# A change to a kernel

A Trainium2 kernel in raw Bass. Each change is traced through the code before it is run; then its result is given, and at the end why.

## The inputs

From the reference program:

~~~python
kernel_name = 'mk_gnn_ffn_d2_gnn_r16_b8f389'
~~~

The reference program's inputs, by name, type and shape:

~~~text
x: float32 [3125, 256]
src: int32 [100000]
dst: int32 [100000]
edge_weight: float32 [100000]
L0_gnn_weight: float32 [5, 256, 256]
L0_gnn_w_ih: float32 [768, 256]
L0_gnn_w_hh: float32 [768, 256]
L0_gnn_b_ih: float32 [768]
L0_gnn_b_hh: float32 [768]
L0_ffn_W1: float32 [256, 1024]
L0_ffn_b1: float32 [1024]
L0_ffn_Wg: float32 [1024, 8]
L0_ffn_bg: float32 [8]
L0_ffn_Wd: float32 [8, 1024, 256]
L0_ffn_bd: float32 [8, 256]
L1_gnn_W: float32 [8, 256, 32]
L1_gnn_a: float32 [8, 160]
L1_ffn_gate_w: float32 [256, 16]
L1_ffn_gate_b: float32 [16]
L1_ffn_w1: float32 [16, 256, 512]
L1_ffn_b1: float32 [16, 512]
L1_ffn_w2: float32 [16, 512, 256]
L1_ffn_b2: float32 [16, 256]
L1_ffn_gamma: float32 [256]
L1_ffn_beta: float32 [256]
~~~

## The kernel

This version passes the check below. Parts that the changes do not touch are left out, as marked.

~~~python
import numpy as np
import concourse.bass as bass
from concourse import mybir
from contextlib import ExitStack
F32 = mybir.dt.float32
I32 = mybir.dt.int32
BF = mybir.dt.bfloat16
ALU = mybir.AluOpType
ACT = mybir.ActivationFunctionType
AX = mybir.AxisListType.X
AXY = mybir.AxisListType.XY
N = 3125
NB = 25
# ... lines 14 to 25 left out
NG = 7
# ... lines 27 to 31 left out
MEMW = 53200
# ... lines 33 to 36 left out
class Arena:
    def __init__(self, mem):
        self.mem = mem
        self.top = 0
    def mk(self, *dims, dt=F32):
# ... lines 42 to 47 left out
        assert self.top <= MEMW, self.top * 4
        v = self.mem[:, o:o + words]
# ... lines 50 to 60 left out
        self.sem = sem
        self.n = 0
    def mark(self, ins):
        ins.then_inc(self.sem, 1)
        self.n += 1
        return self.n
def bc(ap, shape):
    return ap.broadcast_to(shape)
def rows_of(b):
    return TAIL if b == NB - 1 else 128
def block_at(o):
    return NB - 1 - o
# ... lines 73 to 75 left out
    at = (o % 4) * 128
# ... lines 77 to 82 left out
    for sem, value in ends:
        engine.wait_ge(sem, value)
HEAD = "const bf edges0 edges1 table zeros zeroed0 zeroed1 tails"
NZEROED = NG * 8
def head_sync(q, a, cn, eds, zt, s, ADS, r, ro):
    for h, m in enumerate(eds):
# ... lines 89 to 92 left out
        if h == 0:
            for dst, name in ((cn.cst[:, :, :], "c_sq"), (cn.pairs, "c_pairs"), (cn.pidx, "c_pidx"),
                              (cn.tailc, "c_tail"), (cn.epsc, "c_eps"), (cn.trash, "c_trash")):
                q.dma_start(dst, a[name]).then_inc(s["const"].sem, 16)
    for h, m in enumerate(eds):
        q.dma_start(m.sgn.rearrange("p l c -> p (l c)").bitcast(mybir.dt.uint16),
                    spread(a[f"c_sgn1_{h}"].rearrange("l c -> (l c)"))).then_inc(s["table"].sem, 16)
    q.dma_start(cn.sgn.rearrange("p l c -> p (l c)"),
                spread(a["c_sgn"].rearrange("l c -> (l c)"))).then_inc(s["table"].sem, 16)
    for l in range(5):
        q.dma_start(r.wts[:, 2 * l:2 * l + 2, :], a["weightT"][l].rearrange("(k p) n -> p k n", p=128)).then_inc(ro["wt"].sem, 16)
    q.dma_start(r.wih[:, :, :], a["w_ihT"].rearrange("(k p) n -> p k n", p=128)).then_inc(ro["wt"].sem, 16)
    q.wait_ge(*s["zeros"](1))
    q.wait_ge(*s["edges0"](64))
    q.wait_ge(*s["edges1"](64))
    q.wait_ge(*s["table"](48))
# ... lines 109 to 113 left out
def head_vector(v, cn, s, hbuf):
    v.memset(hbuf[0][:, 24, :], 0.0).then_inc(s["tails"].sem, 1)
    v.wait_ge(*s["const"](96))
    v.tensor_copy(cn.identb, cn.ident).then_inc(s["bf"].sem, 1)
def head_gpsimd(g, zt, s):
    g.memset(zt, 0.0).then_inc(s["zeros"].sem, 1)
# ... lines 120 to 158 left out
    out, at = [], 0
# ... lines 160 to 191 left out
        ins = v.tensor_tensor(dst, src, sign_of(m, where, level, j0, j1), ALU.mult)
    return ins
def into(t, PS, part, ident):
    src, (bank, rows, cols) = part
# ... lines 196 to 246 left out
def products_tensor(t, r, ro, PS, turn):
    for g in range(3 * turn, min(3 * turn + 3, PRODUCTS)):
        l, f, lo, hi, bank = product_of(g)
        t.wait_ge(*ro["wt"](96))
        if g >= 3:
            t.wait_ge(*ro["wi"](g - 2))
# ... lines 253 to 255 left out
        ins.then_inc(ro["wi_ps"].sem, 1)
def products_scalar(c, r, ro, PS, g):
    if g < PRODUCTS:
        l, f, lo, hi, bank = product_of(g)
        c.wait_ge(*ro["wi_ps"](g + 1))
        c.activation(r.products[l][:, f, lo:hi], PS[:, bank, 0:hi - lo], ACT.Copy).then_inc(ro["wi"].sem, 1)
def edges_tensor(t, m, s, PS, ident, r, ro):
    for i, (where, kind, block, n, turns, buf) in enumerate(weights_plan(m)):
# ... lines 264 to 267 left out
        for part in turn_parts(m, where, m.K[i % NK], 0):
            ins = into(t, PS, part, ident)
# ... lines 270 to 273 left out
        for part in turn_parts(m, where, m.W["T" if where == "toN" else "N"][buf], 2):
            ins = into(t, PS, part, ident)
        ins.then_inc(s["wt"].sem, 1)
        if where == "toT" and not m.second:
            products_tensor(t, r, ro, PS, turns // 2)
# ... lines 279 to 287 left out
def edges_scalar(c, m, loaded, s, PS, r, ro):
    c.wait_ge(*loaded)
    for where, kind, block, n, turns, buf in weights_plan(m):
# ... lines 291 to 304 left out
        if where == "T" and turns and block in (64, 16, 4) and not m.second:
            products_scalar(c, r, ro, PS, 3 * (turns // 2 - 1) + (64, 16, 4).index(block))
# ... lines 307 to 309 left out
        before = plan[i - NK + 2]
# ... lines 311 to 317 left out
    new, still = halves(m.K[(i + 1) % NK][0:P], C, kind, block)
# ... lines 319 to 323 left out
        ins = v.tensor_tensor(hi, a, b, ALU.max)
    for x, y in zip(alone, still):
        ins = v.tensor_copy(y, x)
# ... lines 327 to 344 left out
        ins = v.copy_predicated(o, bc(masks[0].unsqueeze(2), list(o.shape)), w[:, :, ::-1, :])
# ... lines 346 to 350 left out
def edges_vector(v, m, hd, loaded, s, st, PS):
# ... lines 352 to 369 left out
    for i in range(len(plan) + 2):
        if i < len(plan):
            if plan[i][0] == "toN" and plan[i][4] == 0:
                v.wait_ge(*hd["table"](48))
# ... lines 374 to 376 left out
SCATTER = "step first0 first1 scattered0 scattered1 held held_ps due"
# ... lines 378 to 397 left out
def cells_tensor(t, m, ed, s, es, PS, ident):
# ... lines 399 to 414 left out
    for part in turn_parts(ed, "toN", m.SX, 0):
        into(t, PS, part, ident)
    for part in turn_parts(ed, "toN", m.fa, 2):
        ins = into(t, PS, part, ident)
# ... lines 419 to 423 left out
def cells_vector(v, m, ed, cn, s, es, hd, st, PS, aidx):
# ... lines 425 to 464 left out
    v.wait_ge(*hd["const"](96))
# ... lines 466 to 490 left out
def due_memory(ar):
    m = Box()
    m.held = ar.mk(NG)
# ... lines 494 to 497 left out
def due_vector(v, m, cm, cn, s, PS):
    st = Steps(s["held"].sem)
    A, _, _ = PIECES[1]
    one = bc(cn.ones[0:A, 0:1], [A, 640])
    for p in range(NG):
        st.mark(v.scalar_tensor_tensor(cm.EQ[:, 0:640], cm.K, 512.0 * 4096 * (p + 1), one, ALU.is_lt, ALU.mult,
                                       accum_out=m.held[0:A, p:p + 1]))
# ... lines 505 to 514 left out
    for n in range(2):
        st.mark(v.tensor_scalar(m.held, m.f, 1.0 - n, None, ALU.add))
        v.wait_ge(st.sem, st.n)
        st.mark(v.tensor_copy(m.i, m.held))
# ... lines 519 to 521 left out
        st.mark(v.tensor_copy(m.held, m.h))
        v.wait_ge(st.sem, st.n)
        st.mark(v.tensor_scalar(m.held, m.held, 16.0 * CGRP, float(LANDED[1][n]), ALU.mult, ALU.min))
        v.wait_ge(st.sem, st.n)
        v.tensor_copy(m.due[n], m.held).then_inc(s["due"].sem, 1)
        v.wait_ge(*s["due"](n + 1))
def due_tensor(t, m, cn, s, PS):
    t.wait_ge(*s["held"](NG))
    A, _, _ = PIECES[1]
    t.matmul(PS[:, 4, 0:NG], lhsT=cn.ones[0:A, :], rhs=m.held[0:A, :], start=True,
             stop=True).then_inc(s["held_ps"].sem, 1)
LISTS = "step loaded counts counts_ps turned keys kt listed ends seg segs"
def lists_memory(ar):
    m = Box()
    m.A, m.J = 104, 8
    at = ar.top
# ... lines 538 to 559 left out
    assert beside + 2560 <= ar.top
    m.early = [ar.mem[:, at + 512 * k:at + 512 * k + 512] for k in range(4)]
    m.early += [ar.mem[:, beside + 512 * k:beside + 512 * k + 512] for k in range(5)]
# ... lines 563 to 607 left out
def lists_turn(t, m, s, PS, ident, turn):
# ... lines 609 to 614 left out
    parts = list(turn_parts(m, "toT" if back else "toN", m.K[i % 2], 0))
    for h in range(2):
        for src, (_, rows, cols) in parts[4 * h:4 * h + 4]:
# ... lines 618 to 623 left out
def lists_first(v, m, cn, s, st, PS):
    A, K = m.A, m.K
# ... lines 626 to 676 left out
    new, still = halves(m.K[(i + 1) % 2][0:P], C, kind, block)
    for (a, b), (lo, hi) in zip(old, new):
        v.tensor_tensor(lo, a, b, ALU.min)
        ins = v.tensor_tensor(hi, a, b, ALU.max)
    for x, y in zip(alone, still):
        ins = v.tensor_copy(y, x)
# ... lines 683 to 752 left out
    m.st, m.mv, m.sd, m.nb = ar.mk(NB, 6), ar.mk(NB, 2), ar.mk(NB), ar.mk(NB)
# ... lines 754 to 773 left out
def ln_scalar(c, m, s, dst, src, epsc):
    c.wait_ge(*s["ln_var"](NB))
    c.activation(m.sd, m.mv[:, :, 1], ACT.Sqrt, bias=epsc).then_inc(s["ln_sd"].sem, 1)
# ... lines 777 to 782 left out
LAST = NG - 1
# ... lines 784 to 790 left out
def first_items(q):
    return [range(20, 25), range(0, 20)] if q == LAST else in_items(0, NB)
# ... lines 793 to 798 left out
def planned():
    ring, gathers, parts, beside, behind = [], {}, [], {}, {}
# ... lines 801 to 803 left out
    def part(q, items, banks):
        parts.append(Part(q, items, banks, all(x.q != q for x in parts)))
        return len(parts) - 1
    f = 0
    for q in range(NG):
        at = []
        for k, outs in enumerate(first_items(q)):
            at.append(put(Item(0, q, outs, k, f)))
            f += 1
        gathers[0, q] = at
        if q:
            early = [(i, [o for o in ring[i].outs if o < 4 * q]) for i in at]
            beside[q] = part(q, [x for x in early if x[1]], (3, 7))
        jobs = BEHIND.get(q, ())
        behind[q] = []
        for e, (p, lo, hi) in enumerate(jobs):
            items = [(put(Item(0, p, outs, k)), list(outs)) for k, outs in enumerate(in_items(lo, hi))]
            behind[q].append(part(p, items, (3, 7) if (len(jobs) - 1 - e) % 2 == 0 else (0, 1)))
    for l in range(1, 5):
        for q in range(NG):
            gathers[l, q] = [put(Item(l, q, outs, k)) for k, outs in enumerate(in_items(24, 25) if l == 1 else in_items(0, NB))]
    return ring, gathers, parts, beside, behind
LOADS, GATHERS, PARTS_EARLY, BESIDE, BEHIND_OF = planned()
NPANELS = len(LOADS)
FIRSTS = [i for i, x in enumerate(LOADS) if x.f is not None]
EARLY_MORE = {max(GATHERS[0, q + 1][0] - 4, GATHERS[0, q][-1]): GATHERS[0, q + 1][0] for q in BEHIND}
def kept(i):
    return 16 * sum(k % NPAN == i % NPAN for k in FIRSTS if k <= i)
def used(l, q):
# ... lines 833 to 838 stand in the diff
    q.dma_start(dst[:, 0:24, :], src[0:3072, :].rearrange("(b p) d -> p b d", p=128)).then_inc(sem, 16)
    q.dma_start(dst[0:TAIL, 24, :], src[3072:N, :]).then_inc(sem, 16)
def rounds_sync(q, a, m, s, hd, ADS, lm, li, SEGD, du, ce, WID):
    q.wait_ge(*s["wi"](PRODUCTS))
    for l in range(1, 5):
        q.dma_start(WID[l - 1], m.products[l].rearrange("p f n -> p (f n)")).then_inc(s["wi_out"].sem, 16)
    q.wait_ge(*s["wi_out"](64))
    q.wait_ge(*hd["tails"](1))
    load_rows(q, m.hbuf[0], a["x"], s["x"].sem)
    q.dma_start(m.whh[:, :, :], a["w_hhT"].rearrange("(k p) n -> p k n", p=128)).then_inc(s["w"].sem, 16)
    q.dma_start(m.brz, spread(a["b_ih"][0:512])).then_inc(s["w"].sem, 16)
    q.dma_start(m.bt, spread(a["b_hh"][0:512])).then_inc(s["w"].sem, 16)
    q.dma_start(m.bin_, spread(a["b_ih"][512:768])).then_inc(s["w"].sem, 16)
    q.dma_start(m.bhn, spread(a["b_hh"][512:768])).then_inc(s["w"].sem, 16)
    of_first, of_second = (AD[0:ASIZE, :].rearrange("(q p n) o -> q p (n o)", q=NG, p=128) for AD in ADS)
    def sides(matrix, dst, i):
        x = LOADS[i]
        w, n = cols_of(x.q), len(x.outs)
        b = block_at(x.outs[-1])
        src = matrix[x.q, :, b * 512:(b + n) * 512]
        if w == slice(0, 512):
            return src, dst.rearrange("p a b -> p (a b)")[:, 0:n * 512]
        return src.rearrange("p (a b) -> p a b", a=n)[:, :, w], sub_panel(dst, x)
    def panel(i):
        src, dst = sides(of_first, m.pan[i % NPAN], i)
# ... lines 864 to 874 left out
    def products(l):
        q.dma_start(m.WI[l % 2].rearrange("p f n -> p (f n)"), WID[l - 1]).then_inc(s["wi_in"].sem, 16)
# ... lines 877 to 882 left out
    q.wait_ge(*s["ht"](NB))
    q.wait_ge(*s["brz"](1))
    for i in range(2):
        more(i)
    for i, x in enumerate(LOADS):
# ... lines 888 to 895 left out
        if x.l in (1, 2, 3) and x.k == 0 and x.q == 3:
            q.wait_ge(*s["nn_ps"](NB * x.l))
# ... lines 898 to 918 left out
def rounds_tensor_first(t, m, s, PS, ident):
    for b in range(NB):
        t.wait_ge(*ln_ready(s, b))
        if b >= 2:
            t.wait_ge(*s["ht"](b - 1))
# ... lines 924 to 926 left out
def rounds_tensor(t, m, cn, s, PS, lm, li):
    ident = cn.ident
    t.wait_ge(*s["ht"](NB))
    t.wait_ge(*s["w"](80))
    issued = 0
    for q in range(NG):
        rounds_first(t, m, s, PS, q, issued, ident)
        if q and q < LAST:
            issued += 1
        rounds_panel(t, m, s, PS, 0, q, ident, li, None, evicted(issued, (2, 3)))
        if q == LAST:
            rounds_part(t, m, s, PS, BESIDE[q], q)
        for n in BEHIND_OF[q]:
            rounds_part(t, m, s, PS, n, q)
            issued += 1
    for l in range(1, 5):
        for q in range(NG + 1):
            level = level_at(l, q - 1) if q else None
            if q < NG:
                rounds_gather(t, m, s, PS, l, q, ident, lm, li, level)
                if q and listed_at(l, q - 1) == KEYS:
                    lists_count(t, lm, cn, li, PS)
            if q >= 1:
                rounds_panel(t, m, s, PS, l, q - 1, ident, li, level)
def outs_of(p):
    return range(4 * p, min(4 * p + 4, NB))
def rounds_panel(t, m, s, PS, l, p, ident, li, level, parts=0):
    t.wait_ge(*s["agg_v"](NG * l + p + 1))
    t.wait_ge(*s["agg_a"](NG * l + p + 1))
    if level:
        t.wait_ge(*li["turned"](turned_until(level)))
    for k, o in enumerate(outs_of(p)):
# ... lines 959 to 966 stand in the diff
    x = LOADS[i]
    w, b = cols_of(x.q), block_at(o)
    pan = sub_panel(m.pan[i % NPAN], x)
    for f in range(2):
        ins = t.matmul(PS[:, banks[f], w], lhsT=h[:, b, f * 128:(f + 1) * 128], rhs=pan[:, x.outs[-1] - o, :],
                       start=start, stop=stop)
    return ins
def rounds_part(t, m, s, PS, n, q):
    part = PARTS_EARLY[n]
    if part.banks == (0, 1):
        t.wait_ge(*s["agg_a"](q + 1))
# ... lines 978 to 983 stand in the diff
        if LOADS[i].f is None:
            t.wait_ge(*s[f"panel{i % NPAN}"](16 * (i // NPAN + 1)))
        for o in outs:
            t.wait_ge(*s["h_new"](o + 1))
            ins = rounds_products(t, m, PS, m.hbuf[1], part.banks, i, o, o == first, o == last)
        ins.then_inc(s["panel_used"].sem, 1)
def rounds_first(t, m, s, PS, q, issued, ident):
    at = GATHERS[0, q]
    early = dict(PARTS_EARLY[BESIDE[q]].items) if 0 < q < LAST else {}
    first, last = LOADS[at[0]].outs[0], LOADS[at[-1]].outs[-1]
    if q == LAST:
        for o in outs_of(q - 1):
            rounds_turn(t, m, s, PS, 0, o, ident)
    for k, i in enumerate(at):
        t.wait_ge(*s["summed"](LOADS[i].f + 1))
        if k == 0 and q:
            t.wait_ge(*s["agg_a"](q))
            t.wait_ge(*s["agg_v"](q))
            t.wait_ge(*s["part"](evicted(issued, (0, 1))))
        for o in LOADS[i].outs:
            ins = rounds_products(t, m, PS, m.hbuf[0], (0, 1), i, o, o == first, o == last)
        if q == LAST:
            if i == at[-1]:
                ins.then_inc(s["gathered"].sem, 1)
        elif i not in early:
            ins.then_inc(s["panel_used"].sem, 1)
# ... lines 1010 to 1015 stand in the diff
                ins = rounds_products(t, m, PS, m.hbuf[1], (3, 7), i, o, o == 0, o == 4 * q - 1)
            ins.then_inc(s["panel_used"].sem, 1)
        if 0 < q < LAST and k < 4:
            rounds_turn(t, m, s, PS, 0, 4 * q - 4 + k, ident)
def rounds_gather(t, m, s, PS, l, q, ident, lm, li, level):
    at = GATHERS[l, q]
    first, last = LOADS[at[0]].outs[0], LOADS[at[-1]].outs[-1]
    for k, i in enumerate(at):
        t.wait_ge(*s[f"panel{i % NPAN}"](16 * (i // NPAN + 1)))
        if k == 0:
            t.wait_ge(*s["agg_a"](l * NG + q))
            t.wait_ge(*s["agg_v"](l * NG + q))
        for o in LOADS[i].outs:
            t.wait_ge(*s["h_new"](NB * (l - 1) + o + 1))
            ins = rounds_products(t, m, PS, m.hbuf[l % 2], (0, 1), i, o, o == first, o == last)
        ins.then_inc(s["panel_used"].sem, 1)
        if k == 0 and level:
            t.wait_ge(*s["rz_read"](NB * l + 4 * (q - 1)))
            lists_turn(t, lm, li, PS, ident, 2 * level - 2)
        if k == 2 and level and level <= LAST_LEVEL:
            lists_turn(t, lm, li, PS, ident, 2 * level - 1)
        if l > 1 and q == 0 and k < 2:
            rounds_turn(t, m, s, PS, l - 1, NB - 2 + k, ident)
    if l == 1 and q == 0:
        rounds_turn(t, m, s, PS, 0, NB - 1, ident)
def rounds_gates(t, m, s, PS, l, o):
    i, b = NB * l + o, block_at(o)
    (at, n), r = place_of(o), i % 2
    ag = m.aggT[o // 4 % 2]
    t.wait_ge(*s["ht"](i + 1))
    if l:
        t.wait_ge(*s["wi_in"](16 * l))
    else:
        t.wait_ge(*s["wi"](PRODUCTS))
# ... lines 1050 to 1065 stand in the diff
def rounds_turn(t, m, s, PS, l, o, ident):
    i, b = NB * l + o, block_at(o)
    n = rows_of(b)
    t.wait_ge(*s["h_new"](i + 1))
    t.wait_ge(*s["ht"](NB + i))
    for f in range(2):
# ... lines 1072 to 1078 stand in the diff
        c.activation(m.hT[:, b, :, :], two(PS[:, 6 + b % 2, 0:256]), ACT.Copy).then_inc(s["ht"].sem, 1)
    def turned(l, o):
        i, b = NB * l + o, block_at(o)
        n = rows_of(b)
        c.wait_ge(*s["ht_ps"](NB + i + 1))
        c.activation(m.hT[:, b, :, 0:n], two(PS[:, 6, 0:256])[:, :, 0:n], ACT.Copy).then_inc(s["ht"].sem, 1)
    def evict(l, q):
        w = cols_of(q)
        if l or q < LAST:
            c.wait_ge(*s["panel_used"](used(l, q)))
        else:
            c.wait_ge(*s["gathered"](1))
        if l * NG + q >= 2:
            c.wait_ge(*s["nn_ps"](gates_until(l, q - 2)))
        c.activation(m.aggT[q % 2][:, 0, w], PS[:, 0, w], ACT.Copy).then_inc(s["agg_a"].sem, 1)
    def gates(l, q):
        for o in outs_of(q):
            i = NB * l + o
            n, r = rows_of(block_at(o)), i % 2
            zr, t3 = m.rz[r][0:n], m.nn[r][0:n]
            c.wait_ge(*s["rz_read"](i + 1))
# ... lines 1100 to 1113 stand in the diff
                evict(l, q)
            if q >= 1:
                gates(l, q - 1)
        if l < 4:
            turned(l, NB - 1)
def gates_until(l, q):
    if q < 0:
        l, q = l - 1, q + NG
    return NB * l + min(4 * q + 4, NB)
def rounds_vector_first(v, m, s):
    v.memset(m.hbuf[1][:, 24, :], 0.0).then_inc(s["tail"].sem, 1)
    v.wait_ge(*s["w"](80))
    v.tensor_tensor(m.brz, m.brz, m.bt, ALU.add).then_inc(s["brz"].sem, 1)
    v.wait_ge(*s["x"](32))
    ln_vector(v, m.ln, s, m.hbuf[0], m.hbuf[0])
    v.wait_ge(*s["brz"](1))
def rounds_vector(v, m, s, PS, cn, lm, L, li, lst):
    st = Steps(s["g_step"].sem)
    v.wait_ge(*s["tail"](1))
    def evict(l, q):
        w = cols_of(q)
        if l or q < LAST:
            v.wait_ge(*s["panel_used"](used(l, q)))
        else:
            v.wait_ge(*s["gathered"](1))
        if l * NG + q >= 2:
            v.wait_ge(*s["nn_ps"](gates_until(l, q - 2)))
        if l != 1:
            v.tensor_copy(m.aggT[q % 2][:, 1, w], PS[:, 1, w]).then_inc(s["agg_v"].sem, 1)
            return
        if q == 0:
            v.wait_ge(*s["part"](len(PARTS_EARLY)))
        for f, name in enumerate(("agg_a", "agg_v")):
            v.tensor_tensor(m.aggT[q % 2][:, f, w], PS[:, f, w], m.early[q][f][:, w], ALU.add).then_inc(s[name].sem, 1)
    def part(n):
        x = PARTS_EARLY[n]
        w = cols_of(x.q)
        v.wait_ge(*s["panel_used"](x.items[-1][0] + 1))
        if not x.fresh:
            v.wait_ge(*s["part"](n))
        for f in range(2):
            early = m.early[x.q][f][:, w]
            if x.fresh:
                ins = v.tensor_copy(early, PS[:, x.banks[f], w])
# ... lines 1158 to 1163 stand in the diff
        firsts = [LOADS[i].f for i in GATHERS[0, q + 1]] if q < LAST else []
        evict(0, q)
        if 0 < q < LAST:
# ... lines 1167 to 1173 stand in the diff
                for _ in range(2):
                    rounds_sum(v, m, s, firsts.pop(0))
            part(n)
        for f in firsts:
            rounds_sum(v, m, s, f)
    part(BESIDE[LAST])
    for l in range(1, 5):
        for q in range(NG + 1):
            if q < NG:
                evict(l, q)
            if q >= 1:
                for o in outs_of(q - 1):
                    rounds_update(v, m, s, PS, st, l, o)
            step, level = listed_at(l, q), level_at(l, q)
            if step == KEYS:
                lists_first(v, lm, cn, li, lst, PS)
            elif step == BLOCKS:
                lists_blocks(v, lm, L, cn, lst)
                lists_within(v, lm, li, range(1, 5))
            elif step == WITHIN:
                lists_within(v, lm, li, range(5, 8))
            elif level and level <= LAST_LEVEL:
                lists_level(v, lm, cn, li, PS, level)
            elif level:
                lists_last(v, lm, L, li, lst, PS)
def rounds_sum(v, m, s, f):
    i = FIRSTS[f]
    pan, more = sub_panel(m.pan[i % NPAN], LOADS[i]), sub_panel(m.more[f % 2], LOADS[i])
    v.wait_ge(*s[f"panel{i % NPAN}"](16 * (i // NPAN + 1)))
    v.wait_ge(*s[f"more{f % 2}"](16 * (f // 2 + 1)))
    v.tensor_tensor(pan, pan, more, ALU.add).then_inc(s["summed"].sem, 1)
def rounds_update(v, m, s, PS, st, l, o):
    i, b = NB * l + o, block_at(o)
    n, r = rows_of(b), i % 2
# ... lines 1208 to 1219 stand in the diff
    v.tensor_tensor(t3, t3, m.bin_[0:n], ALU.add).then_inc(s["n_in"].sem, 1)
    v.wait_ge(*s["n_tanh"](i + 1))
    st.mark(v.tensor_tensor(h1, h0, t3, ALU.subtract))
    v.wait_ge(st.sem, st.n)
    st.mark(v.tensor_tensor(h1, h1, z, ALU.mult))
    v.wait_ge(st.sem, st.n)
    v.tensor_tensor(h1, h1, t3, ALU.add).then_inc(s["h_new"].sem, 1)
def residual_sync(q, a, X, ro, s, h, hs):
    q.wait_ge(*ro["panel_used"](NPANELS))
    hidden_weights(q, a, h, hs)
    q.wait_ge(*ro["h_new"](4 * NB + 20))
    q.dma_start(X[:, 5:24, :], a["x"][640:3072, :].rearrange("(b p) d -> p b d", p=128)).then_inc(s["x0"].sem, 16)
    q.dma_start(X[0:TAIL, 24, :], a["x"][3072:N, :]).then_inc(s["x0"].sem, 16)
    for o in range(20, NB):
        b = block_at(o)
        q.wait_ge(*ro["h_new"](4 * NB + o + 1))
        q.dma_start(X[:, b, :], a["x"][b * 128:b * 128 + 128, :]).then_inc(s[f"x{o - 19}"].sem, 16)
def residual_gpsimd(g, X, ro, s, hold):
    for o in range(NB):
        b = block_at(o)
        if o < 20:
            g.wait_ge(*s["x0"](32))
        else:
            g.wait_ge(*s[f"x{o - 19}"](16))
        g.wait_ge(*ro["h_new"](4 * NB + o + 1))
        g.tensor_tensor(X[:, b, :], X[:, b, :], hold[:, b, :], ALU.add).then_inc(s["x_new"].sem, 1)
# ... lines 1246 to 1254 left out
    m.ts, m.pt, m.ex, m.st = (ar.mk(nE) for _ in range(4))
# ... lines 1256 to 1266 left out
        ins = t.matmul(PS[:, 2 + lo // 512, 0:hi - lo], lhsT=cn.ones, rhs=oh[:, lo:hi], start=True, stop=True)
# ... lines 1268 to 1331 left out
def slots_tensor(t, m, s, PS, bank, chunk, chunks):
    t.wait_ge(*s["slots_in"](3 * chunk + 3))
    for b in range(NB):
        n = rows_of(b)
        ins = t.matmul(PS[:, bank, 0:2 * m.NT], lhsT=m.R[0:n, b, :], rhs=m.T2[0:n, b, :, :].rearrange("p k t -> p (k t)"),
                       start=(chunk == 0 and b == 0), stop=(chunk == chunks - 1 and b == NB - 1))
# ... lines 1338 to 1355 left out
def hidden_memory(ar, panels):
# ... lines 1357 to 1370 left out
    assert ar.top >= panels
# ... lines 1372 to 1440 left out
def hidden_scalar(c, m, s, PS, epsc):
    ln_scalar(c, m.ln, s, m.Y, m.X, epsc)
# ... lines 1443 to 1534 left out
def experts_tensor(t, m, h, cn, s, PS, eregs):
# ... lines 1536 to 1538 left out
    for i in range(NT0 + 1):
        if i < NT0:
            t.wait_ge(*s[f"hs{i % NRG}"](16 * (i // NRG + 1)))
            for half in range(2):
                if i >= 2:
                    t.wait_ge(*s["cp_v" if half else "cp_a"](i - 1))
                for k in range(4):
                    c = 4 * half + k
                    ins = t.transpose(PS[:, 2 * (i % 2) + half, k * 128:(k + 1) * 128],
# ... lines 1548 to 1640 left out
NODES = {"w": 80, "bias": 16, "pen": None, "x_new": NB, "stats": NB, "mv": NB, "sd": 5, "rsd": 5, "nb": 5, "y": NB, "coef": 1, "half": 1,
# ... lines 1642 to 1681 left out
def nodes_scalar(c, m, s, PS, epsc):
    def deviations(k):
        w = slice(5 * k, 5 * k + 5)
        c.wait_ge(*s["mv"](5 * k + 5))
        c.activation(m.ln.sd[:, w], m.ln.mv[:, w, 1], ACT.Sqrt, bias=epsc).then_inc(s["sd"].sem, 1)
# ... lines 1687 to 1716 left out
def nodes_gpsimd(g, x, m, s, es, YS0):
# ... lines 1718 to 1720 left out
    g.wait_ge(*s["half"](1))
    for b in range(NB + GATHERS_AHEAD):
        if b < NB:
            n = rows_of(b)
# ... lines 1725 to 1733 left out
def nodes_coefficients(v, m, s, st):
# ... lines 1735 to 1739 left out
    v.tensor_scalar(m.a5h, m.av5[:, 4, :], 0.5, None, ALU.mult).then_inc(s["half"].sem, 1)
# ... lines 1741 to 1754 left out
def nodes_vector(v, h, m, s, es, PS):
    ln = m.ln
    for i in range(NB + LOW_AT):
        if i < NB:
            n = rows_of(i)
# ... lines 1760 to 1848 left out
def logits_tensor(t, m, nd, L, cn, s, PS, pregs):
    parts = nd.H3.rearrange("p b n -> p (b n)")
# ... lines 1851 to 1856 left out
        ins = t.matmul(PS[:, 7, 0:256], lhsT=nd.A[:, 120 - a:248 - a], rhs=m.x[p % NXD], start=(p % 16 == 0), stop=False)
# ... lines 1858 to 1865 left out
    for n in range(NP2 + 5):
        if n < NP2:
# ... lines 1868 to 1881 left out
            for f in range(2):
                for part in range(3):
                    t.matmul(PS[:, bank, f * 256:f * 256 + 256], lhsT=parts[:, bass.ds(at * 99 + (part * NROW + 8 + f * 128), 128)],
                             rhs=slots, start=False, stop=(f == 1 and part == 2))
# ... lines 1886 to 1888 left out
            own = parts[:, bass.ds(at * 99, 3 * NROW)].rearrange("p (t n) -> p t n", t=3)[:, :, 0:8]
# ... lines 1890 to 1948 left out
        v.tensor_tensor(nd.AT[:, lo:hi], nd.AT[:, lo:hi], x, ALU.max).then_inc(s["at"].sem, 1)
# ... lines 1950 to 2017 left out
PARTS = [*range(12, 12 - NSUB, -1), *range(13 - NSUB)]
MAXIMA = {"ends_ps": 1, "carry": 2, "carry_ps": 1, "carried": 1, "fwd": 1, "top": 13,
          "sub": 13 - NSUB, "sub_g": NSUB, "e": 13, "back_ps": 13, "lin": 13}
def maxima_memory(ar):
    m = Box()
    m.ends = ar.mk(4, 128)
    m.t1, m.t2, m.t3, m.t4 = (ar.mk(129) for _ in range(4))
# ... lines 2025 to 2027 left out
def maxima_tensor(t, m, fr, nd, s, last, PS, ident):
# ... lines 2029 to 2032 left out
        ins = t.transpose(PS[0:1, 0, k * 128:(k + 1) * 128], x, ident)
# ... lines 2034 to 2036 left out
        ins = t.transpose(PS[:, 1, k:k + 1], m.back[0:1, k, :], ident[0:1, 0:1])
    ins.then_inc(s["carry_ps"].sem, 1)
    for k, part in enumerate(PARTS):
# ... lines 2040 to 2042 left out
        for j in range(4):
            g = 4 * part + j
            ins = t.transpose(PS[:, 2 + k % 4, j * 128:(j + 1) * 128], nd.MX[:, g * 128:(g + 1) * 128], ident)
        ins.then_inc(s["back_ps"].sem, 1)
def maxima_scalar(c, m, nd, s, PS):
    for k in range(14):
# ... lines 2049 to 2055 left out
        if k:
            part = PARTS[k - 1]
            c.wait_ge(*s["back_ps"](k))
            c.activation(nd.lin[:, 4 * part:4 * part + 4, :, :].rearrange("p g a h -> p (g a h)"),
                         PS[:, 2 + (k - 1) % 4, :], ACT.Copy).then_inc(s["lin"].sem, 1)
def subtracted(e, nd, part):
    x = slice(512 * part, 512 * part + 512)
# ... lines 2063 to 2067 left out
def maxima_vector(v, m, nd, s, st, PS):
    LAST, HEAD, WHOLE, LINK = range(4)
# ... lines 2070 to 2076 left out
    t1, t2, t3, t4 = (x[0:1] for x in (m.t1, m.t2, m.t3, m.t4))
    st.mark(v.tensor_tensor(t1[:, 0:128], e[:, LINK, :], e[:, WHOLE, :], ALU.add))
    st.mark(v.memset(t2[:, 127:128], -BIG))
    st.mark(v.memset(t3[:, 0:1], -BIG))
# ... lines 2081 to 2083 left out
    st.mark(v.tensor_tensor_scan(t3[:, 1:129], t1[:, 0:128], e[:, LAST, :], -BIG, ALU.add, ALU.max))
# ... lines 2085 to 2092 left out
    v.tensor_tensor(b[:, 0, :].rearrange(ha, h=8), t3[:, 0:128].rearrange("p (h a) -> p h a", h=8),
# ... lines 2094 to 2142 left out
        "mark": NPAIR, "near": 16, "steps": 3, "wv": tiles_by(NPAIR - 1)[0], "wg": tiles_by(NPAIR - 1)[1],
        "mm": NPAIR, "acc": NPAIR + 1, "inv": 1, "x_g": 12}
def lin_ready(s, i):
    return s["lin"](max(PARTS.index(part) for part in range((2 * i % 52 + 1) // 4 + 1)) + 1 if i < NWAVE else 13)
# ... lines 2147 to 2246 left out
                            ALU.is_equal).then_inc(s["mark"].sem, 1)
# ... lines 2248 to 2264 left out
def gates_memory(ar, rec_top, base_top):
# ... lines 2266 to 2271 left out
    m.hT = [ar.mk(4, 128) for _ in range(3)]
    ar.top = rec_top
# ... lines 2274 to 2284 left out
    assert ar.top <= base_top
    ar.top = base_top
# ... lines 2287 to 2293 left out
    ar.top = max(ar.top, base_top + 16 * D)
    m.tok = ar.mk(NT1, dt=I32)
    m.cnt, m.pt, m.pi, m.st, m.off = ar.mk(17), ar.mk(16), ar.mk(16, dt=I32), ar.mk(16), ar.mk(16)
# ... lines 2297 to 2306 left out
    m.w1 = [ar.mk(2, 512), ar.mem[:, gates_at:gates_at + 1024].rearrange("p (k n) -> p k n", k=2)]
    ar.top = max(ar.top, after_route)
    assert ar.top <= m.x_top
    ar.top = base_top
# ... lines 2311 to 2314 left out
INDIRECT = "ti hs0 hs1 hs2 yg0 yg1 yg2 yg3 yg4 yg5 yg6 yg7 ring0 ring1 ring2 ring3 ring4 ring5 ring6 ring7 xs0 xs1 xs2".split()
ROWS2 = {"w": ("w", 80), "xd": ("x", 32), "we": ("wt", 96), "yd": ("stored0", kept(FIRSTS[-1] // NPAN * NPAN)), "x_new": ("h_new", 5 * NB),
         "stats": ("rz_ps", 5 * NB), "mv": ("nn_ps", 5 * NB), "sd": ("rz_read", 5 * NB), "rsd": ("nn_read", 5 * NB),
         "nb": ("rz_sig", 5 * NB), "y": ("n_in", 5 * NB), "yt_ps": ("ht_ps", 5 * NB), "yt": ("ht", 5 * NB),
# ... lines 2319 to 2398 left out
def rows2_scalar(c, m, s, ss, PS, epsc):
    def deviations(k):
        w = slice(LNS[k - 1] if k else 0, LNS[k])
        c.wait_ge(*s["mv"](LNS[k]))
        c.activation(m.ln.sd[:, w], m.ln.mv[:, w, 1], ACT.Sqrt, bias=epsc).then_inc(s["sd"].sem, 1)
# ... lines 2404 to 2444 left out
def gates2_tensor(t, m, s, cn, PS):
# ... lines 2446 to 2454 left out
        ins = t.matmul(PS[:, 2 + lo // 512, 0:min(512, n - lo)], lhsT=cn.ones, rhs=m.G[:, lo:min(lo + 512, n)], start=False,
                       stop=True)
    ins.then_inc(s["counts"].sem, 1)
    for k in range(2):
# ... lines 2459 to 2461 left out
        for b in range(NB):
            n = rows_of(b)
# ... lines 2464 to 2499 left out
                         ALU.add).then_inc(s["before"].sem, 1)
# ... lines 2501 to 2569 left out
EXPERTS2 = {"xs0": 352, "xs1": 336, "xs2": 336, "xt_ps": NT1, "xt": NT1, "h_ps": NT1, "w1": NT1,
            "ht": 4 * NT1, "o_ps": NT1, "o": NT1, "st0": 512, "st1": 512}
# ... lines 2572 to 2583 left out
def experts2_tensor(t, m, ls, gs, s, cn, PS, pregs):
# ... lines 2585 to 2596 left out
    for i in range(NT1 + 2):
        r = i % 2
        if i < NT1:
            t.wait_ge(*s["xt"](i + 1))
            if i >= 3:
                t.wait_ge(*s["ht"](4 * (i - 2)))
# ... lines 2603 to 2612 left out
        if i >= 2:
            j = i - 2
            t.wait_ge(*s["ht"](4 * j + 4))
# ... lines 2616 to 2618 left out
            for k in range(4):
                ins = t.matmul(PS[:, 6 + j % 2, 0:256], lhsT=m.hT[j % 3][:, k, :],
                               rhs=m.W2[:, bass.ds(v * 1024 + k * 256, 256)], start=(k == 0), stop=(k == 3))
            ins.then_inc(s["o_ps"].sem, 1)
def experts2_scalar(c, m, gs, s, PS, aregs):
    c.wait_ge(*gs["eo"](1))
    c.reg_load(aregs, m.eo[0:1, 1, 0:8])
    for j in range(NT1):
# ... lines 2627 to 2632 left out
        for k in range(4):
            c.activation(m.hT[j % 3][:, k, :], PS[:, 2 + j % 3, k * 128:(k + 1) * 128], ACT.Relu,
                         bias=m.b1c[:, bass.ds(v + k, 1)]).then_inc(s["ht"].sem, 1)
# ... lines 2636 to 2673 left out
    at = NLG * 256
    f.yg = [m.W1[:, i * 256:(i + 1) * 256] for i in range(NLG)]
    f.X = m.W2[:, 0:NB * D].rearrange("p (b d) -> p b d", b=NB)
    f.st = m.W1[:, at:at + NB * 6].rearrange("p (b n) -> p b n", b=NB)
# ... lines 2678 to 2715 left out
def finish_gpsimd(g, m, f, s, YSR):
    for u in range(2 * NB):
        b, k = u // 2, u % 2
        n = rows_of(b)
# ... lines 2720 to 2724 left out
def finish_scalar(c, f, s, epsc):
    lo = 0
    for hi in ENDS:
        c.wait_ge(*s["mv"](hi))
        c.activation(f.sd[:, lo:hi], f.mv[:, lo:hi, 1], ACT.Sqrt, bias=epsc).then_inc(s["sd"].sem, 1)
        lo = hi
def finish_vector(v, m, f, s, PS):
    lo, groups = 0, 0
    for b in range(NB):
        n = rows_of(b)
# ... lines 2735 to 2763 left out
        self.sem = sem
# ... lines 2765 to 2767 left out
class Signals:
# ... lines 2769 to 2773 left out
    def fresh(self, name):
        self.made += 1
        return self.ctx.enter_context(self.nc.semaphore(f"{name}_{self.made}"))
# ... lines 2777 to 2780 left out
    def again(self, used, names):
        return {name: Signal(used[old].sem, count) for name, (old, count) in names.items()}
    def stage(self, counts, indirect=(), keep=()):
        out = {}
        at = [sum((name in indirect) == kind for name in keep) for kind in (False, True)]
        for name, n in counts.items():
            if n is None:
                out[name] = Signal(self.fresh(name), 0)
                continue
            kind = name in indirect
            pool, k = self.pools[kind], at[kind]
            while k >= len(pool):
                pool.append([self.fresh("indirect" if kind else "stage"), 0])
            out[name] = Signal(*pool[k])
            pool[k][1] += n
            at[kind] += 1
        return out
def program(nc, a, out):
    ctx = ExitStack()
    with ctx:
        v, c, t, g, q = nc.vector, nc.scalar, nc.tensor, nc.gpsimd, nc.sync
        engines = (v, c, t, g, q)
        mem = ctx.enter_context(nc.sbuf_tensor("mem", [128, MEMW], F32))
        PS = ctx.enter_context(nc.psum_tensor("PS", [128, 8, 512], F32))
        ar, sg = Arena(mem), Signals(nc, ctx)
        def dram(name, shape, dt):
            return nc.dram_tensor(name, shape, dt, kind="Internal").ap()
        def join(ends):
            for e in engines:
                start_of(e, ends)
        ADS = [dram(name, (ASIZE + TRASH, 1), F32) for name in ("adjacency", "adjacency_more")]
        HD = dram("gat_rows", (NB * 128, NROW), F32)
        SPL = dram("gathered_rows", (T2 // 2, 128, 2 * NROW), F32)
        SLD = dram("edge_slots", (T2 * 128, 1), BF)
        SEGD = dram("edge_sources", (T2 * 128 + 2, 1), F32)
        YD = dram("moe_in", (NB * 128, D), F32)
        YSR = dram("moe_out", (NT1 * 128, D), F32)
# ... lines 2818 to 2823 stand in the diff
        cn.ident, cn.iota, cn.lowt, cn.upt, cn.ones = (cn.cst[:, i, :] for i in range(5))
        cn.pidx, cn.epsc, cn.tailc = ar.mk(1), ar.mk(1), ar.mk(1)
        cn.pairs = ar.mk(T2 // 2)
        cn.identb = ar.mk(128, dt=BF)
        rec_top = ar.top
        L = Box()
        L.nsl = ar.mk(T2)
        L.idxD = ar.mk(T2, dt=I32)
# ... lines 2832 to 2843 stand in the diff
        r.brz = ar.mk(512)
        r.bin_, r.bhn = ar.mk(256), ar.mk(256)
        more_at = ar.top
        r.WI.append(ar.mk(2, 768))
        r.bt = ar.mk(512)
        r.ln = ln_memory(ar)
        wide = r.hbuf[0].rearrange("p b d -> p (b d)")
        r.wts = wide[:, 0:2560].rearrange("p (a b) -> p a b", a=10)
        r.products = [r.WI[0], *(wide[:, 2560 + 1536 * k:4096 + 1536 * k].rearrange("p (f n) -> p f n", f=2) for k in range(2)),
                      r.whh, r.WI[1]]
        ar.top = more_at
        r.more = [ar.mk(5, 512)]
        cn.sgn = ar.mk(7, 128)
        lists_top = ar.top
        lm = lists_memory(ar)
        r.more.append(lm.room)
        late_top = ar.top
        r.hbuf.append(ar.mk(NB, D))
        r.hT = ar.mk(NB, 2, 128)
        r.aggT = [ar.mk(2, 512) for _ in range(2)]
        r.rz = [ar.mk(512) for _ in range(2)]
        r.nn = [ar.mk(256) for _ in range(2)]
        pan_at = ar.top
        r.pan = [ar.mk(5, 512) for _ in range(NPAN)]
        late_end = ar.top
        rest = r.wih.rearrange("p k n -> p (k n)")
        halves_of = [*lm.early, *(rest[:, 512 * k:512 * k + 512] for k in range(3))]
        r.early = [halves_of[2 * k:2 * k + 2] for k in range(6)]
        r.early.append([ar.mk(128) for _ in range(2)])
        ar.top = late_top
        eds = [edges_memory(ar, k) for k in range(2)]
        cn.trash = ar.mk(640)
        cmem = cells_memory(ar)
        cms = [cells_of(cmem, ed) for ed in eds]
        assert ar.top <= late_end
# ... lines 2879 to 2885 stand in the diff
        t.wait_ge(*hd["const"](96))
        sc = sg.stage(dict.fromkeys(SCATTER.split()))
        st = Steps(sc["step"].sem)
        es = ce = None
        for k, (ed, cm, SF, aidx) in enumerate(zip(eds, cms, SFS, AIDX)):
            es = sg.twice(edges_counts(ed), es, edges_counts(eds[0]))
            ce = sg.twice(cells_counts(ed), ce, cells_counts(eds[0]))
            loaded = hd[f"edges{k}"](64)
            if k == 0:
                edges_gpsimd(g, ed, es)
            edges_tensor(t, ed, es, PS, cn.ident, r, ro)
            edges_scalar(c, ed, loaded, es, PS, r, ro)
            edges_vector(v, ed, hd, loaded, es, st, PS)
            cells_tensor(t, cm, ed, ce, es, PS, cn.ident)
            cells_scalar(c, cm, ed, ce, PS, SF)
            cells_vector(v, cm, ed, cn, ce, es, hd, st, PS, aidx)
            g.wait_ge(*hd[f"zeroed{k}"](16 * NZEROED))
            cells_gpsimd(g, ed, SF, aidx, ce, sc, ADS[k], "scattered" if k else "first", NCELLS[k])
        for n in range(2):
            q.wait_ge(*hd[f"zeroed{n}"](16 * NZEROED))
        li = sg.stage(dict.fromkeys(LISTS.split()))
        due_vector(v, du, cms[1], cn, sc, PS)
        rounds_vector_first(v, r, ro)
        lst = Steps(li["step"].sem)
        rounds_vector(v, r, ro, PS, cn, lm, L, li, lst)
        rounds_sync(q, a, r, ro, hd, ADS, lm, li, SEGD, du, sc, WID)
# ... lines 2912 to 2918 stand in the diff
        rs = sg.again(ro, RESIDUAL)
        hs = sg.stage(HIDDEN)
        xm = Box()
        xm.X = r.hbuf[0]
        x_top = rounds_top + NB * D
        ar.top = x_top
        h = hidden_memory(ar, pan_at)
        h.X = xm.X
        residual_sync(q, a, xm.X, ro, rs, h, hs)
        residual_gpsimd(g, xm.X, ro, rs, r.hbuf[1])
        join([ro["h_new"](5 * NB), rs["x_new"](NB), li["segs"](48)])
        hidden_sync(q, a, h, hs, HR)
        hidden_tensor(t, h, hs, PS, cn.ident)
        hidden_scalar(c, h, hs, PS, cn.epsc)
        hidden_vector(v, h, cn, hs, own, PS)
        join([hs["oh"](1), hs["wd"](128), hs["hr0"](144), hs["hr1"](128), hs["hr2"](128)])
        ar.top = h.top
        m = experts_memory(ar)
        ar.top = x_top
        nd, early_end = nodes_memory(ar, base_top)
        assert early_end <= rounds_top
        nd.X = xm.X
        es = sg.stage(EXPERTS, INDIRECT)
        ns = sg.stage(NODES, keep=[*EXPERTS])
# ... lines 2943 to 2950 left out
        nodes_scalar(c, nd, ns, PS, cn.epsc)
# ... lines 2952 to 2956 left out
        gs = sg.stage(LOGITS | MAXIMA | SUMS, INDIRECT)
        fr, fr_end = first_runs_memory(ar, early_end)
        assert fr_end <= rounds_top
# ... lines 2960 to 2965 left out
        nd.MX = mem[:, nd.parts_top:nd.parts_top + LROW]
# ... lines 2967 to 2982 left out
        m = gates_memory(ar, rec_top, base_top)
        m.X = xm.X
        ld = sg.again(ro, ROWS2)
        rows2_sync(q, a, m, ld, gs, XD, YD)
        rows2_vector(v, m, sm, ld, gs, own, PS)
        rows2_scalar(c, m, ld, gs, PS, cn.epsc)
        rows2_tensor(t, m, ld, gs, cn, PS)
        join([ld["lg"](NB), ld["xd"](16 * GRP)])
        gs = sg.stage(GATES2, INDIRECT, keep=[])
# ... lines 2992 to 2994 left out
        xs = sg.stage(EXPERTS2, INDIRECT, keep=[*GATES2])
# ... lines 2996 to 3003 left out
        fs = sg.stage(FINISH, INDIRECT)
        finish_sync(q, a, m, f, fs, XD, out)
        finish_gpsimd(g, m, f, fs, YSR)
        finish_scalar(c, f, fs, cn.epsc)
        finish_tensor(t, f, cn, fs, PS)
        finish_vector(v, m, f, fs, PS)
def constants():
    e = np.arange(128)
    sq = np.zeros((128, 5, 128), np.float32)
# ... lines 3013 to 3018 left out
    fillb = np.zeros((104, 2, NBLK), np.float32)
# ... lines 3020 to 3027 left out
    mask = np.zeros((128, 8), np.float32)
# ... lines 3029 to 3049 left out
def piece(v, h, pad):
    A, J, _ = PIECES[h]
    first = np.zeros(E, bool)
# ... lines 3053 to 3085 left out
~~~

## The check

Each version is built for the chip and then run in the instruction-level simulator with its race detector on. The run must end, and the outputs must be finite and agree with the reference within bounds. A version can fail by a data race, a semaphore race, a deadlock, NaN or inf, wrong values, a read of memory that it has not written, or a refusal by the build. The simulator fills memory that was never written with NaN and refuses most reads of bytes that still belong to an earlier tile.

## Change 1, to the kernel above

~~~diff
--- before.py
+++ after.py
@@ -833,6 +833,15 @@
     return GATHERS[l, q][-1] + 1
 def evicted(n, banks):
     return max([0] + [k + 1 for k in range(n) if set(PARTS_EARLY[k].banks) & set(banks)])
+HALF_SEMS = {"half": ("zeros", 1), "half_ps": ("bf", 1), "half_out0": ("edges0", 64), "half_out1": ("edges1", 64),
+             "half_out2": ("table", 48), "half_in0": ("const", 96), "half_in1": ("zeroed0", 16 * NZEROED),
+             "half_in2": ("zeroed1", 16 * NZEROED)}
+HALVES = 16
+NHELD = 3
+def halves_until(o):
+    return min(max(o - 4, 0), HALVES)
+def held_store(o):
+    return 16 * (o // NHELD + 1)
 ROUNDS = (LN_SEMS + " x w wt wi_ps wi wi_out wi_in panel0 panel1 panel2 more0 more1 summed stored0 stored1 stored2 panel_used agg_a agg_v ht_ps ht rz_ps nn_ps rz_read "
           "nn_read rz_sig n_in n_tanh h_new brz g_step tail gathered part")
 def load_rows(q, dst, src, sem):
@@ -959,8 +968,24 @@
         if k == 1 and parts:
             t.wait_ge(*s["part"](parts))
         rounds_gates(t, m, s, PS, l, o)
+        if l == 0 and 4 <= o < HALVES + 4:
+            if k == 0 and parts:
+                t.wait_ge(*s["part"](parts))
+            rounds_half(t, m, s, PS, o)
         if o and 0 < l < 4 and o < NB - 1:
             rounds_turn(t, m, s, PS, l, o - 1, ident)
+def rounds_half(t, m, s, PS, o):
+    b, r = block_at(o - 4), (o + 1) % 2
+    n = rows_of(b)
+    t.wait_ge(*s["ht"](NB + o - 3))
+    t.wait_ge(*s["rz_read"](o))
+    t.wait_ge(*s["nn_read"](o))
+    for f in range(2):
+        t.matmul(PS[0:n, 2 + r, :], lhsT=m.hT[:, b, f, 0:n], rhs=m.whh[:, f, 0:512], start=(f == 0), stop=(f == 1))
+    for f in range(2):
+        ins = t.matmul(PS[0:n, 4 + r, 256:512], lhsT=m.hT[:, b, f, 0:n], rhs=m.whh[:, f, 512:768],
+                       start=(f == 0), stop=(f == 1))
+    ins.then_inc(s["half_ps"].sem, 1)
 def turned_until(level):
     return 1 + 4 * min(level, LAST_LEVEL) + (2 if level > LAST_LEVEL else 0)
 def rounds_products(t, m, PS, h, banks, i, o, start, stop):
@@ -978,6 +1003,7 @@
         t.wait_ge(*s["agg_v"](q + 1))
     else:
         t.wait_ge(*s["rz_read"](24 if q == LAST else 4 * q + 4))
+        t.wait_ge(*s["half"](halves_until(24 if q == LAST else 4 * q + 4)))
     t.wait_ge(*s["part"](evicted(n, part.banks)))
     first, last = part.items[0][1][0], part.items[-1][1][-1]
     for i, outs in part.items:
@@ -1010,6 +1036,7 @@
         else:
             if k == 0:
                 t.wait_ge(*s["rz_read"](4 * q))
+                t.wait_ge(*s["half"](halves_until(4 * q)))
                 t.wait_ge(*s["part"](evicted(issued, (3, 7))))
             for o in early[i]:
                 t.wait_ge(*s["h_new"](o + 1))
@@ -1050,16 +1077,19 @@
     if i >= 2:
         t.wait_ge(*s["rz_read"](i - 1))
         t.wait_ge(*s["nn_read"](i - 1))
+    if l == 0:
+        t.wait_ge(*s["half"](halves_until(o)))
+    halved = l == 1 and o < HALVES
     rz = PS[0:n, 2 + r, :]
     for f in range(2):
-        t.matmul(rz, lhsT=ag[:, f, at:at + n], rhs=m.WI[l % 2][:, f, 0:512], start=(f == 0), stop=False)
-    for f in range(2):
+        ins = t.matmul(rz, lhsT=ag[:, f, at:at + n], rhs=m.WI[l % 2][:, f, 0:512], start=(f == 0), stop=(halved and f == 1))
+    for f in range(0 if halved else 2):
         ins = t.matmul(rz, lhsT=m.hT[:, b, f, 0:n], rhs=m.whh[:, f, 0:512], start=False, stop=(f == 1))
     ins.then_inc(s["rz_ps"].sem, 1)
     for f in range(2):
-        t.matmul(PS[0:n, 4 + r, 0:256], lhsT=ag[:, f, at:at + n], rhs=m.WI[l % 2][:, f, 512:768],
-                 start=(f == 0), stop=(f == 1))
-    for f in range(2):
+        ins = t.matmul(PS[0:n, 4 + r, 0:256], lhsT=ag[:, f, at:at + n], rhs=m.WI[l % 2][:, f, 512:768],
+                       start=(f == 0), stop=(f == 1))
+    for f in range(0 if halved else 2):
         ins = t.matmul(PS[0:n, 4 + r, 256:512], lhsT=m.hT[:, b, f, 0:n], rhs=m.whh[:, f, 512:768],
                        start=(f == 0), stop=(f == 1))
     ins.then_inc(s["nn_ps"].sem, 1)
@@ -1072,7 +1102,7 @@
         ins = t.transpose(PS[:, 6, f * 128:f * 128 + n], m.hbuf[(l + 1) % 2][0:n, b, f * 128:(f + 1) * 128],
                           ident[0:n, 0:n])
     ins.then_inc(s["ht_ps"].sem, 1)
-def rounds_scalar(c, m, s, PS, epsc):
+def rounds_scalar(c, m, s, PS, epsc, HALF):
     ln_scalar(c, m.ln, s, m.hbuf[0], m.hbuf[0], epsc)
     for b in range(NB):
         c.wait_ge(*s["ht_ps"](b + 1))
@@ -1100,14 +1130,31 @@
             c.activation(zr, zr, ACT.Sigmoid).then_inc(s["rz_sig"].sem, 1)
             c.wait_ge(*s["n_in"](i + 1))
             c.activation(t3, t3, ACT.Tanh).then_inc(s["n_tanh"].sem, 1)
+            if l == 0 and 4 <= o < HALVES + 4:
+                hold(o - 4)
+            if l == 1 and o + NHELD < HALVES:
+                take(o + NHELD)
             if o and 0 < l < 4:
                 turned(l, o - 1)
+    def hold(o):
+        n = rows_of(block_at(o))
+        c.wait_ge(*s["half"](o + 1))
+        c.dma_start(HALF[o, 0:n], m.held[o % NHELD][0:n]).then_inc(s[f"half_out{o % NHELD}"].sem, 16)
+    def take(o):
+        n = rows_of(block_at(o))
+        if o >= NHELD:
+            c.wait_ge(*s["nn_read"](NB + o - NHELD + 1))
+        c.dma_start(m.held[o % NHELD][0:n], HALF[o, 0:n]).then_inc(s[f"half_in{o % NHELD}"].sem, 16)
     for q in range(NG):
         for o in outs_of(q - 1) if q else ():
             turned(0, o)
         evict(0, q)
         gates(0, q)
     turned(0, NB - 1)
+    for r in range(NHELD):
+        c.wait_ge(*s[f"half_out{r}"](16 * len(range(r, HALVES, NHELD))))
+    for o in range(NHELD):
+        take(o)
     for l in range(1, 5):
         for q in range(NG + 1):
             if q < NG and l > 1:
@@ -1158,6 +1205,14 @@
             else:
                 ins = v.tensor_tensor(early, early, PS[:, x.banks[f], w], ALU.add)
         ins.then_inc(s["part"].sem, 1)
+    def half(o, r):
+        n = rows_of(block_at(o))
+        x = m.held[o % NHELD][0:n]
+        v.wait_ge(*s["half_ps"](o + 1))
+        if o >= NHELD:
+            v.wait_ge(*s[f"half_out{o % NHELD}"](held_store(o - NHELD)))
+        v.tensor_tensor(x[:, 0:512], PS[0:n, 2 + r, :], m.brz[0:n], ALU.add)
+        v.tensor_tensor(x[:, 512:768], PS[0:n, 4 + r, 256:512], m.bhn[0:n], ALU.add).then_inc(s["half"].sem, 1)
     for f in range(5):
         rounds_sum(v, m, s, f)
     for q in range(NG):
@@ -1167,7 +1222,9 @@
             part(BESIDE[q])
         for k, o in enumerate(outs_of(q)):
             rounds_update(v, m, s, PS, st, 0, o)
-            if firsts and not BEHIND_OF[q] and k in (1, 2):
+            if 4 <= o < HALVES + 4:
+                half(o - 4, (o + 1) % 2)
+            if firsts and not BEHIND_OF[q] and k in ((2, 3) if q else (1, 2)):
                 rounds_sum(v, m, s, firsts.pop(0))
         for n in BEHIND_OF[q]:
             if n == BEHIND_OF[q][-1]:
@@ -1208,12 +1265,20 @@
     zr, z, t3 = m.rz[r][0:n], m.rz[r][0:n, 256:512], m.nn[r][0:n]
     h0, h1 = m.hbuf[l % 2][0:n, b, :], m.hbuf[(l + 1) % 2][0:n, b, :]
     v.wait_ge(*s["rz_ps"](i + 1))
-    v.tensor_tensor(zr, PS[0:n, 2 + r, :], m.brz[0:n], ALU.add).then_inc(s["rz_read"].sem, 1)
-    v.wait_ge(*s["nn_ps"](i + 1))
-    st.mark(v.tensor_tensor(t3, PS[0:n, 4 + r, 256:512], m.bhn[0:n], ALU.add))
-    v.wait_ge(st.sem, st.n)
-    v.wait_ge(*s["rz_sig"](i + 1))
-    st.mark(v.tensor_tensor(t3, t3, m.rz[r][0:n, 0:256], ALU.mult))
+    if l == 1 and o < HALVES:
+        held = m.held[o % NHELD][0:n]
+        v.wait_ge(*s[f"half_in{o % NHELD}"](held_store(o)))
+        v.tensor_tensor(zr, PS[0:n, 2 + r, :], held[:, 0:512], ALU.add).then_inc(s["rz_read"].sem, 1)
+        v.wait_ge(*s["rz_sig"](i + 1))
+        st.mark(v.tensor_tensor(t3, held[:, 512:768], m.rz[r][0:n, 0:256], ALU.mult))
+        v.wait_ge(*s["nn_ps"](i + 1))
+    else:
+        v.tensor_tensor(zr, PS[0:n, 2 + r, :], m.brz[0:n], ALU.add).then_inc(s["rz_read"].sem, 1)
+        v.wait_ge(*s["nn_ps"](i + 1))
+        st.mark(v.tensor_tensor(t3, PS[0:n, 4 + r, 256:512], m.bhn[0:n], ALU.add))
+        v.wait_ge(st.sem, st.n)
+        v.wait_ge(*s["rz_sig"](i + 1))
+        st.mark(v.tensor_tensor(t3, t3, m.rz[r][0:n, 0:256], ALU.mult))
     v.wait_ge(st.sem, st.n)
     v.tensor_tensor(t3, t3, PS[0:n, 4 + r, 0:256], ALU.add).then_inc(s["nn_read"].sem, 1)
     v.wait_ge(*s["nn_read"](i + 1))
@@ -2818,6 +2883,7 @@
         HR = dram("hidden_rows", (NB * 128, 1024), F32)
         YS0 = dram("expert_rows", (NT0 * 128, D), F32)
         XD = dram("x_kept", (128, NB * D), F32)
+        HALF = dram("state_halves", (HALVES, 128, 768), F32)
         WID = dram("products", (4, 128, 2 * 768), F32)
         cn = Box()
         cn.cst = ar.mk(5, 128)
@@ -2832,12 +2898,14 @@
         L.slT = ar.mk(1024, dt=BF)
         L.blko, L.blkw = ar.mk(T2 // 2, dt=I32), ar.mk(T2 // 2, dt=I32)
         base_top = ar.top
+        assert rec_top + NHELD * 768 <= base_top
         own = Steps(sg.fresh("vector_step"))
         SFS = [ar.mk(A * J) for A, J, _ in PIECES]
         AIDX = [ar.mk(A * J, dt=I32) for A, J, _ in PIECES]
         du = due_memory(ar)
         rounds_top = ar.top
         r = Box()
+        r.held = [mem[:, rec_top + 768 * k:rec_top + 768 * (k + 1)] for k in range(NHELD)]
         r.hbuf = [ar.mk(NB, D)]
         r.WI = [ar.mk(2, 768)]
         r.whh, r.wih = ar.mk(2, 768), ar.mk(2, 768)
@@ -2879,7 +2947,7 @@
         ar.top = lists_top
         zt = ar.mk(1600)
         hd = sg.stage(dict.fromkeys(HEAD.split()))
-        ro = sg.stage(dict.fromkeys(ROUNDS.split()))
+        ro = sg.stage(dict.fromkeys(ROUNDS.split())) | sg.again(hd, HALF_SEMS)
         head_sync(q, a, cn, eds, zt, hd, ADS, r, ro)
         head_vector(v, cn, hd, r.hbuf)
         head_gpsimd(g, zt, hd)
@@ -2912,7 +2980,7 @@
         due_tensor(t, du, cn, sc, PS)
         rounds_tensor_first(t, r, ro, PS, cn.ident)
         rounds_tensor(t, r, cn, ro, PS, lm, li)
-        rounds_scalar(c, r, ro, PS, cn.epsc)
+        rounds_scalar(c, r, ro, PS, cn.epsc, HALF)
         for n in range(2):
             g.wait_ge(*sc[f"first{n}"](LANDED[0][n]))
             g.wait_ge(*sc[f"scattered{n}"](LANDED[1][n]))
~~~

### Trace

1. Hunks in order.
 - `HALF_SEMS`, `HALVES = 16`, `NHELD = 3`, `halves_until`, `held_store`: eight new names over head semaphores.
 - `rounds_panel`: for l=0 and o=4..19, a `part` wait at k=0 and `rounds_half`.
 - `rounds_half`: banks 2+r and 4+r (columns 256:512), reading hT and whh.
 - `rounds_part` and `rounds_first`: a `half` wait before banks (3,7).
 - `rounds_gates`: a `half` wait at l=0; whh matmuls skipped for l=1, o<16.
 - `rounds_scalar`: `hold` stores and `take` loads on the Activation queue, over DRAM `HALF`.
 - `rounds_vector`: `half`, and rounds_sum moved to k=2,3 for q>0.
 - `rounds_update`: a branch reading `held`.
 - `program`: `HALF`, the assert, `r.held` at rec_top, `ro | sg.again(hd, ...)`, the new argument.

2. Are the semaphore bases right? `again` builds `Signal(used[old].sem, count)`. Printed increments: zeros one memset, 1; bf one copy, 1; const 6 DMAs, 96; table 2+1 DMAs, 48. edges0 and edges1 are waited at 64, zeroed at 16*56=896; their DMA lines are left out, and these match the waits. All come from `dict.fromkeys`, so they are fresh and outside the pools. Closed as far as printed.

3. Can a new increment meet an old wait? Sync waits zeros, edges and table in the head. Scalar and vector wait `loaded`, vector waits table and const, tensor waits const; gpsimd and sync wait zeroed before scatters and rounds. The first `half` increment comes after layer 0 update 4, which depends on panels read from scattered matrices, on x, and on both edge passes. Each printed old wait lies upstream of it.

4. rounds_half, first trip o=4: b=24, n=53, r=1, banks 3 and 5. It waits `ht(NB+1)`, which is turned(0,0), then `rz_read(4)` and `nn_read(4)`, update 3 being the last update before it to read banks 3 and 5. gates(4) uses banks 2 and 4. gates(5) returns to 3 and 5 and waits `half(halves_until(5))`=half(1), this product's read. Middle o=11: block_at(7)=17, r=0, banks 2 and 4, waits ht(NB+8), rz_read(11); gates(12) waits half(8). Last o=19: block_at(15)=9, r=0; gates(20) waits half(16). Closed.

5. Does bank 3 collide with a partial panel? The parts that touch bank 3 use (3,7). The old wait sat at k=1 because gates reach bank 3 there; the half at k=0 has r=1 and also reaches bank 3, and the added `if k == 0 and parts` wait precedes it. In the other direction, `rounds_part` after panel q waits half(4q), capped at 16: halves through o=4q+3 number 4q. The beside part waits half(4q-4), those of panel q-1. Both match.

6. Accumulation: the rz group opens with start at f=0 over the whole bank, f=1 adds. The n half opens its own group in bank 4+r, whose columns 0:256 are already read by nn_read(o). By the Trainium skill's PSUM page a first matmul clears bits over the bank, not data, and the earlier groups there have ended with stop, so no open group is lost. In the halved gates, f=1 has start=False, stop=True, and `ins` is bound before `ins.then_inc`. Columns 256:512 are unwritten there and the new update branch reads only 0:256.

7. Does hT hold the right state? turned(0,o-4) writes hT[b] with the layer 0 result, the state layer 1 multiplies by whh. In layer 1 turned(1,·) overwrites it only after tensor's later ht_ps. Tensor waits w(80) for whh. The held sum adds brz (b_ih+b_hh) to rz and bhn to the n part, the same terms as the replaced path. Values agree.

8. Deadlock in layer 0 at o=4: tensor issues gates(4), half(4). Vector runs update(4), which needs scalar's sigmoid and tanh; scalar issues these before `hold(0)`. Vector then waits half_ps(1), whose tensor waits are updates 0..3, turned(0,0) and `part(1)`, which vector issues before update(4). turned(0,0) is issued by scalar before evict(0,1), and tensor's rounds_turn for it is in rounds_first(1). Scalar's hold(0) waits half(1) and continues. At o=7, vector's half(3) waits half_out0 at 16, from hold(0), issued earlier. No cycle.

9. Slot reuse across the store: half(3) waits held_store(0)=16; half(15), slot 0, waits held_store(12)=80, stores 0,3,6,9,12. Only one store per semaphore is in flight, since hold(o) needs half(o+1), which needed the previous store. The DMA page's warning on two transfers sharing a semaphore is met.

10. Loads: scalar waits 96, 80, 80, which are 6, 5 and 5 stores, so HALF is fully landed and the slots are free. take(0..2) follow. gates(1,o) issues take(o+3) for o≤12, covering 3..15. take(3) waits nn_read(NB+1), after both reads of held[0] by update(1,0). Update(1,15) waits half_in0 at 96: loads 0,3,6,9,12,15. Only 53 rows of HALF[0] are stored and only 53 read. Scalar's n_in wait comes after nn_read on vector, so take does not stall.

11. New update branch: zr = PSUM + held, one PSUM input, legal. rz_sig is waited before the multiply. t3 lies in m.nn[r], last read by update i-2; vector waited for its tanh, and in update i-1 for a mark issued after its last add. The multiply is marked, then nn_ps is waited, then the shared `v.wait_ge(st.sem, st.n)` precedes the add. Steps counts its own marks; one fewer per update is harmless unless a left-out table fixes g_step's total, and the printed entries name none.

12. Moved sums: at q=1 without BEHIND work, sums run after k=2 and k=3, following `half`. Their panels need slots freed by gathers of q, already issued by tensor. Tensor's panel q waits no sum. The pops still keep order, with the remainder summed afterwards.

13. Does `held` fit? Lines 2830 to 2833 give nsl T2, idxD T2, slT 512 words, blko and blkw T2/2 each: 3*T2+512. T2's definition is left out; nd.lin has 52 groups of 16 tiles by 8 heads, suggesting 832, so 3008 words against 2304. slT's 1024 entries agree. The assert would hold.

14. Does a lists step write L while held lives? Held covers nsl, idxD, slT and part of blko. L is passed to lists_blocks and lists_last; `listed_at` is left out. m.early takes nine halves in the lists' own memory, read by evict(1,0) to evict(1,4). The early halves start at `at`, the start of lists_memory, where working buffers such as K are likely to lie, so lists_first probably cannot start before q=4 of layer 1. At q=4 vector runs updates 12..15 before the step, in program order on one engine, and their half_in waits cover the last loads. That supports safety but does not prove the omitted schedule.

15. DMA shapes: HALF[o, 0:n] and held[0:n] are both n by 768 fp32, SBUF to DRAM and back, issued from Activation, no cast. Legal.

16. No fault is met. The riskiest new access is `held` lying over L; what likely closes it is that the updates that read `held` come ahead of the list steps that write L. Next is bank 3 at k=0, closed by the added part wait. Forecast: the version runs through and agrees.

Verdict before the run: it passes the check (chance of passing: 84 in 100).

### Result

The version passed the check.

## Why change 1 passed

A near version deadlocked:

~~~text
DeadlockException: Deadlock detected!
simulate(): machine quiescent with 12 timeline(s) still parked — deadlock:
  Core 0: SP waits for PE, PE waits for DVE, DVE waits for SP.
  Core 0: SP is stuck at I-11240 (EventSemaphore, just before kernel.py:873): panel_used_33 (Sem132) is 5 and must be >= 6. PE I-11921 (Matmult, kernel.py:996) would add 1, but comes 8 instructions after I-11910, where PE is stuck; 159 more instructions would add to it.
[cut]
~~~

From that version to this one:

~~~diff
--- before.py
+++ after.py
@@ -840,5 +840,5 @@
 NHELD = 3
 def halves_until(o):
-    return min(max(o - 3, 0), HALVES)
+    return min(max(o - 4, 0), HALVES)
 def held_store(o):
     return 16 * (o // NHELD + 1)
~~~

The new products borrow banks 2 to 5 between ordinary gate products, so a later use of a borrowed bank must come after vector's read of the half in it, and a tensor wait for that may name only halves the tensor queue has already issued. `rounds_panel` issues the first half only at `4 <= o`, after `rounds_gates` for o=4. By o=4q there are 4q-4 halves, capped at 16, and `min(max(o - 4, 0), HALVES)` gives that count.

The near version subtracts 3. `halves_until(4)` becomes 1, although half 0 stands later on the same queue. The first tensor waits with this value follow panel 0: `halves_until(4 * q + 4)` in `rounds_part` if q=0 has a (3,7) part (`BEHIND` is left out), otherwise `halves_until(4 * q)` in `rounds_first` at q=1. The message has `panel_used` at 5, its next increment 8 instructions past the stuck PE instruction. Likely that is this `half` wait. DVE then likely sits in `rounds_sum` on a panel load, and SP waits for `panel_used` 6 before loading more.

The deciding rule comes from the code: a queue cannot wait for a product it issues later. With 4 subtracted, every such wait names halves already issued, yet still covers the last half read from the banks reused there: for the gate products, 3 and 5 after an even o, 2 and 4 after an odd one. Subtracting 4 is thus both enough and no more than allowed.

The trace in hindsight. The forecast was right. Steps 4 and 5 decided it: gates(5) waits half(1), gates(12) half(8), gates(20) half(16), and the beside part half(4q-4), all issued earlier. Step 8 followed the loop between the engines at o=4. Steps 13 and 14 rested on left-out lines: T2 was guessed as 832, and the lists schedule was inferred from `m.early`. The pass settles that the added assert holds, and in the simulator that the lists do not disturb `held` while it is in use. Step 12 leaned on the left-out `BEHIND`; the pass shows the moved sums do not hang. Chip behaviour was not run.

To carry over. When work is inserted between existing users of a PSUM bank and guarded by a counted wait, recount at each waiting place how many of the counted items the waiting queue has already issued, the first nonzero case above all. One too many hangs the queue on itself, and one too few can leave a bank read unprotected.
